# A change to a kernel

A Trainium2 kernel in Tile for eight cores. Each change is traced through the code before it is run; then its result is given, and at the end why.

## The inputs

From the reference program:

~~~python
kernel_name = 'mk_adj_preln_d4_adj_r2_681554'
~~~

The reference program's inputs, by name, type and shape, before any split over the cores:

~~~text
x: bfloat16 [4096, 128]
adj: bfloat16 [4096, 4096]
L0_gnn_kernel: bfloat16 [128, 128]
L0_gnn_bias: bfloat16 [128]
L0_gnn_beta: bfloat16 [4096]
L1_gnn_H_v: bfloat16 [128, 1]
L2_gnn_W: bfloat16 [128, 256]
L2_gnn_b: bfloat16 [128]
L3_gnn_Wq: bfloat16 [128, 128]
L3_gnn_bq: bfloat16 [128]
L3_gnn_Wk: bfloat16 [128, 128]
L3_gnn_bk: bfloat16 [128]
L3_gnn_Wv: bfloat16 [128, 128]
L3_gnn_bv: bfloat16 [128]
L3_gnn_Ws: bfloat16 [128, 128]
L3_gnn_bs: bfloat16 [128]
L3_gnn_Wb: bfloat16 [384, 1]
~~~

## The kernel

This version passes the check below. Lines that stand in the diff are not repeated here, as marked.

~~~python
import concourse.bass as bass
import concourse.tile as tile
from concourse import mybir
from concourse.bass_isa import ReduceOp
BF = mybir.dt.bfloat16
F32 = mybir.dt.float32
I32 = mybir.dt.int32
AF = mybir.ActivationFunctionType
OP = mybir.AluOpType
AX = mybir.AxisListType
PE, DVE, ACT = mybir.EngineType.PE, mybir.EngineType.DVE, mybir.EngineType.Activation
GROUPS = [list(range(8))]
BIG = 3.0e38
DLO, DHI = 1e-30, 1e34
SHARD = ("core_a", "core_b", "hbm")
def input_shard_spec():
    return {"x": (SHARD, None), "adj": (SHARD, None), "L0_gnn_beta": (SHARD,)}
def kernel(tc, ins, outs):
    nc = tc.nc
    ins = {k: v[tuple(slice(None) for _ in v.shape)] for k, v in ins.items()}
    out = outs[0][:, :] if not isinstance(outs[0], bass.AP) else outs[0]
    x, adj = ins["x"], ins["adj"]
    V, S, T, G = nc.vector, nc.scalar, nc.tensor, nc.gpsimd
    ds = bass.ds
    cms = []
    def pool(name, bufs=1):
# ... lines 27 to 33 stand in the diff
                      in_=x.rearrange("(b p i) f -> p b i f", b=2, i=2))
    def load(eng, name, shape, src):
        t = cp.tile(shape, BF, name=name)
        eng.dma_start(out=t[:], in_=src)
        return t
    S.preload_act_table_set("natural_log_exp_and_others")
    kern = load(nc.scalar, "kern", [128, 128], ins["L0_gnn_kernel"])
    adjv = adj.rearrange("(b p i) m -> p b i m", b=2, i=2)
    CH = [(0, c * 1024, 1024) for c in range(4)] + [(1, c * 1024, 1024) for c in range(3)] + [(1, 3072, 512), (1, 3584, 512)]
    adjn = [nat.tile([128, 2, w], BF, name=f"adjn{n}") for n, (_, _, w) in enumerate(CH)]
# ... lines 44 to 50 stand in the diff
                in_=ins["L0_gnn_beta"].rearrange("(b p i) -> p b i", b=2, i=2))
    bias_b = load(nc.gpsimd, "bias_b", [128, 128], ins["L0_gnn_bias"].unsqueeze(0).to_broadcast([128, 128]))
    hv_b = load(nc.gpsimd, "hv_b", [128, 128], ins["L1_gnn_H_v"].rearrange("f o -> o f").to_broadcast([128, 128]))
    ident = cp.tile([128, 128], BF, name="ident")
    V.memset(ident[:], 0.0)
    G.affine_select(out=ident[:], in_=ident[:], compare_op=OP.not_equal, fill=1.0, base=0,
                    pattern=[[-1, 128]], channel_multiplier=1)
    ident32 = cp.tile([128, 128], F32, name="ident32")
    V.tensor_copy(out=ident32[:], in_=ident[:])
    junk = cp.tile([128, 512], BF, name="junk")
    V.memset(junk[:], 0.0)
    eps_t = cp.tile([128, 1], F32, name="eps_t")
    V.memset(eps_t[:], 1e-5)
    pl0 = cp.tile([128, 4, 130], BF, name="pl0")
    all0 = nat.tile([128, 8, 4, 130], BF, name="all0")
    V.memset(pl0[:, :, 128:130], 1.0)
    pl1 = [cp.tile([128, 2, 132], BF, name=f"pl1{b}") for b in range(2)]
    for b in range(2):
        G.memset(pl1[b][:, :, 128:130], 1.0)
    ones32 = cp.tile([128, 32], BF, name="ones32")
    G.memset(ones32[:], 1.0)
    ones_row = cp.tile([1, 128], BF, name="ones_row")
    G.memset(ones_row[:], 1.0)
# ... lines 74 to 106 stand in the diff
            for i, (d, s) in enumerate(pairs):
                incs.append(cc.remote_dma_broadcast_einops(d, s, remote_sem=cc.sems[i], repeat=pat))
            for i, (d, s) in enumerate(pairs):
                cc.wait_inc(cc.sems[i], incs[i], acquire=[d])
    def unsafe(den, n, cnt, tag):
        cl = wp.tile([128, n], F32, name=f"cl{tag}")
# ... lines 113 to 118 stand in the diff
        flagi = wp.tile([1, 1], I32, name=f"flagi{tag}")
        V.tensor_copy(out=flagi[:], in_=flag[:])
        return flagi
    def If(flagi):
        return tc.If(nc.values_load(flagi[:], min_val=0, max_val=4096), preferred_fallthrough_block=False)
    x1 = cp.tile([128, 4, 128], F32, name="x1")
    x2 = cp.tile([128, 4, 128], F32, name="x2")
    x3 = cp.tile([128, 4, 128], F32, name="x3")
    pl2 = [cp.tile([128, 2, 128], BF, name=f"pl2{b}") for b in range(2)]
    base = cp.tile([128, 4, 128], F32, name="base")
    dgb = cp.tile([128, 4, 128], BF, name="dgb")
    order = [(r, j) for b in range(2) for r in range(8) for j in (2 * b, 2 * b + 1)]
    with tc.psum_pool(name="psa", bufs=1) as pa, tc.psum_pool(name="pst", bufs=4) as pt, \
            tc.manual_schedule(engines={PE, ACT}):
        def tq():
            return pt.tile([128, 4, 128], F32, name="tq")
        acc0 = [pa.tile([128, 2, 130], F32, name=f"acc0{b}") for b in range(2)]
        acc1 = [pa.tile([128, 2, 130], F32, name=f"acc1{b}") for b in range(2)]
        def dummy(n):
            for _ in range(n):
                jp = tq()
                T.matmul(jp[:].rearrange("p k n -> p (k n)"), lhsT=junk[:, 0:128], rhs=junk[:], start=True, stop=True)
        def zero(acc, stop=False):
            T.matmul(acc[:].rearrange("p i f -> p (i f)"), lhsT=junk[:, 0:128], rhs=junk[:, 0:260], start=not stop, stop=stop)
        a0 = all0[:].rearrange("p r j f -> p (r j) f")
        def trans(n, acts):
            b, c0, w = CH[n]
            nb, k0 = w // 256, c0 // 128
            src = adjn[n][:].rearrange("p i m -> p (i m)").bitcast(F32).rearrange("p (i m) -> p i m", i=2)
            for i in range(2):
                j = 2 * b + i
                t = tq()
                for k in range(nb):
                    T.transpose(t[:, k, :], src[:, i, k * 128:(k + 1) * 128], ident32[:])
                tb = t[:].rearrange("p k n -> p (k n)").bitcast(BF).rearrange("p (k n i) -> p k i n", n=128, i=2)
                dst = adjT[:, k0:k0 + 2 * nb, j * 128:(j + 1) * 128].rearrange("p (k i) n -> p k i n", i=2)
                (S.copy if acts[i] else V.tensor_copy)(out=dst, in_=tb[:, 0:nb])
        dummy(8)
        h0 = wp.tile([128, 4, 128], BF, name="h")
# ... lines 158 to 173 stand in the diff
        G.tensor_tensor(out=dgb[:], in0=ident[:].unsqueeze(1).to_broadcast([128, 4, 128]),
                        in1=beta[:].unsqueeze(2).to_broadcast([128, 4, 128]), op=OP.mult)
        G.tensor_tensor(out=base[:], in0=xb[:], in1=bias_b[:].unsqueeze(1).to_broadcast([128, 4, 128]), op=OP.add)
        def mm0(n):
            b, c0, w = CH[n]
            for i in range(2):
                j = 2 * b + i
                for kt in range(c0 // 128, (c0 + w) // 128):
                    T.matmul(acc0[b][:, i, 0:129], lhsT=adjT[:, kt, j * 128:(j + 1) * 128], rhs=a0[:, kt, 0:129],
                             start=False, stop=False)
        def fin0(b):
            for i in range(2):
                j = 2 * b + i
                T.matmul(acc0[b][:, i, 0:129], lhsT=dgb[:, j, :], rhs=pl0[:, j, 0:129], start=False, stop=(i == 1))
            rd = wp.tile([128, 2], F32, name=f"rd0{b}")
            V.reciprocal(out=rd[:], in_=acc0[b][:, :, 128])
            for i in range(2):
                V.scalar_tensor_tensor(out=x1[:, 2 * b + i, :], in0=acc0[b][:, i, 0:128], scalar=rd[:, i:i + 1],
                                       in1=base[:, 2 * b + i, :], op0=OP.mult, op1=OP.add)
            return stats(x1[:], (2 * b, 2 * b + 1))
        def post0(b, mv):
            yield from norm_steps(x1[:], [pl1[b][:, i, 0:128] for i in range(2)], (2 * b, 2 * b + 1), mv)
            for i in range(2):
                sc = wp.tile([128, 128], F32, name=f"sc{i}")
# ... lines 198 to 204 stand in the diff
        for n in range(4):
            mm0(n)
        mv = fin0(0)
        trans(4, (1, 0))
        for _ in post0(0, mv):
            pass
        trans(5, (1, 1))
        mm0(4)
        trans(6, (1, 0))
        mm0(5)
        trans(7, (1, 0))
        mm0(6)
        trans(8, (1, 0))
# ... lines 218 to 225 stand in the diff
        w2, wk, wq, wv, ws = lc[:, 0:2, :].rearrange("p a f -> p (a f)"), lc[:, 2, :], lc[:, 3, :], lc[:, 4, :], lc[:, 5, :]
        wb_b = lc[:, 6:9, :].rearrange("p a f -> p (a f)")
        b2, bv, bs = lc[0:1, 9, :], lc[:, 10, :], lc[:, 11, :]
        bq, wbp = lc[:, 12, 0:1], lc[:, 13, 0:2]
        def late_constants():
            V.tensor_copy(out=lc[0:1, :, 0:1], in_=pl1[1][0:1, 0, 0:14].unsqueeze(2))
            for dst, src in ((w2, ins["L2_gnn_W"]), (wk, ins["L3_gnn_Wk"]), (wq, ins["L3_gnn_Wq"]), (wv, ins["L3_gnn_Wv"]),
                             (ws, ins["L3_gnn_Ws"]), (wb_b, ins["L3_gnn_Wb"].rearrange("f o -> o f").to_broadcast([128, 384])),
                             (b2, ins["L2_gnn_b"].unsqueeze(0)), (bv, ins["L3_gnn_bv"].unsqueeze(0).to_broadcast([128, 128])),
                             (bs, ins["L3_gnn_bs"].unsqueeze(0).to_broadcast([128, 128])), (bq, ins["L3_gnn_bq"].unsqueeze(1))):
                nc.sync.dma_start(out=dst, in_=src)
            wbv = ins["L3_gnn_Wb"].rearrange("(g c h) o -> h c (g o)", g=3, h=4)
            for h in range(4):
                for g in range(2):
                    nc.sync.dma_start(out=wbp[32 * h:32 * h + 32, g:g + 1], in_=wbv[h, :, 2 * g:2 * g + 1])
        w2T = cp.tile([128, 2, 128], BF, name="w2T")
        def mm1(e, src, last=False):
            for j in range(4):
                T.matmul(acc1[j // 2][:, j % 2, 0:129], lhsT=e[:, j * 128:(j + 1) * 128], rhs=src[:, 0:129],
                         start=False, stop=last and j % 2 == 1)
        def unit1(n):
            r, jj = order[n]
            kt = 4 * r + jj
            src = all1[jj // 2][:, r, jj % 2, :]
            e = w1.tile([128, 512], BF, name="e")
            S.activation(out=e[:], in_=adjT[:, kt, :], func=AF.Exp, scale=src.bitcast(F32)[:, 65:66])
            V.tensor_tensor(out=e[:], in0=e[:], in1=msk[:, kt, :], op=OP.min)
            mm1(e, src, n == 31)
        chain = post0(1, mv)
        for n in range(32):
            unit1(n)
            if n in (5, 6, 7):
                next(chain, None)
            if n == 8:
                late_constants()
            if n == 26:
                tp2 = tq()
                tp2b = tp2[:, 0, :].bitcast(BF).rearrange("p (i f) -> p i f", i=2)
                for i in range(2):
                    T.transpose(tp2b[:, i, :], w2[:, i * 128:(i + 1) * 128], ident[:])
                V.tensor_copy(out=w2T[:], in_=tp2b)
        dn1 = wp.tile([128, 4], F32, name="dn1")
        rd1 = wp.tile([128, 4], F32, name="rd1")
# ... lines 269 to 288 stand in the diff
                M = fp.tile([128, 512], F32, name="M")
                V.memset(R[:], -BIG)
                def logit(r, j):
                    mn = fp.tile([128, 512], F32, name="mn")
                    a = adjT[:, ds(r * 4 + j, 1), :].rearrange("p k n -> p (k n)")
                    src = all1[j // 2][:, ds(r, 1), j % 2, :].rearrange("p r f -> p (r f)")
                    V.tensor_scalar(out=mn[:], in0=a, scalar1=0.0, scalar2=-1e30, op0=OP.is_equal, op1=OP.mult)
                    V.scalar_tensor_tensor(out=mn[:], in0=a, scalar=src.bitcast(F32)[:, 65:66], in1=mn[:],
                                           op0=OP.mult, op1=OP.add)
                    return mn, src
                with tc.For_i(0, 8, 1) as r:
                    for j in range(4):
                        mn, _ = logit(r, j)
                        V.tensor_max(out=R[:], in0=R[:], in1=mn[:])
                G.partition_all_reduce(M[:], R[:], 128, ReduceOp.max)
                for b in range(2):
                    zero(acc1[b])
                with tc.For_i(0, 8, 1) as r:
                    for j in range(4):
                        mn, src = logit(r, j)
                        V.tensor_sub(out=mn[:], in0=mn[:], in1=M[:])
                        e = fp.tile([128, 512], BF, name="ef")
                        S.activation(out=e[:], in_=mn[:], func=AF.Exp)
                        mm1(e, src)
# ... lines 313 to 328 stand in the diff
                  in_=ident[:].rearrange("p (h c) -> p h c", h=4))
    wAp = cp.tile([128, 1], F32, name="wAp")
    G.tensor_tensor(out=wAp[:], in0=wbp[:, 0:1], in1=wbp[:, 1:2], op=OP.add)
    sel = cp.tile([128, 4], F32, name="sel")
    G.tensor_copy(out=sel[:], in_=ident[:].rearrange("p (h c) -> p h c", h=4)[:, :, 0])
    selb = cp.tile([128, 4], F32, name="selb")
    V.tensor_reduce(out=selb[:], in_=ident[:].rearrange("p (h c) -> p h c", h=4), axis=AX.X, op=OP.add)
    G.tensor_tensor(out=perm[:, 128:132], in0=selb[:], in1=wAp[:].to_broadcast([128, 4]), op=OP.mult)
    bqf = cp.tile([128, 1], F32, name="bqf")
    G.tensor_copy(out=bqf[:], in_=bq)
    wB = cp.tile([128, 128], F32, name="wB")
    G.tensor_tensor(out=wB[:], in0=wb_b[:, 128:256], in1=wb_b[:, 256:384], op=OP.subtract)
    plk = [cp.tile([128, 256], BF, name=f"plk{b}") for b in range(2)]
    plv = [cp.tile([128, 2, 128], BF, name=f"plv{b}") for b in range(2)]
    pl4 = [cp.tile([128, 2, 128], BF, name=f"pl4{b}") for b in range(2)]
    allk = [late.tile([128, 8, 256], BF, name=f"allk{b}") for b in range(2)]
    allv = [late.tile([128, 8, 2, 128], BF, name=f"allv{b}") for b in range(2)]
    all4 = [late.tile([128, 8, 2, 128], BF, name=f"all4{b}") for b in range(2)]
    qT = cp.tile([128, 512], BF, name="qT")
    xr = cp.tile([128, 4, 128], F32, name="xr")
    nz0 = cp.tile([128, 4], F32, name="nz0")
    sm = 1.0 / (32.0 ** 0.5)
    ov = out.rearrange("(r b p i) f -> b p r i f", r=8, b=2, i=2)
    with tc.psum_pool(name="psb", bufs=1) as pa, tc.psum_pool(name="pss", bufs=1) as ps, \
            tc.tile_pool(name="w3", bufs=10) as w3, tc.manual_schedule(engines={PE, ACT}):
        ring, turn = ["s0", "s1", "s2"], 0
        def slot():
            nonlocal turn
            turn += 1
            return ps.tile([128, 2, 512], F32, name=ring[turn % len(ring)])
# ... lines 359 to 365 stand in the diff
                for i in range(2):
# ... lines 367 to 377 stand in the diff
            S.copy(out=aggT[:, 2 * b:2 * b + 2, :].rearrange("p j f -> p (j f)"), in_=agg[b][:, 0:256])
        def ypre(b):
            y = slot()
            for i in range(2):
                T.matmul(y[:, i, 0:128], lhsT=ones_row[:], rhs=b2, start=True, stop=False)
                T.matmul(y[:, i, 0:128], lhsT=h2T[:, 2 * b + i, :], rhs=w2T[:, 0, :], start=False, stop=False)
            return y
        h3 = [wp.tile([128, 2, 128], BF, name=f"h3{b}") for b in range(2)]
        def post2(b, y):
            js = slice(2 * b, 2 * b + 2)
            for i in range(2):
# ... lines 389 to 398 stand in the diff
        def vproj(b):
            vp = bank(1)[:, 0:256].rearrange("p (i f) -> p i f", i=2)
            for i in range(2):
                T.matmul(vp[:, i, :], lhsT=h3T[b][:, i, :], rhs=wv, start=True, stop=True)
            V.tensor_tensor(out=plv[b][:], in0=vp, in1=bv.unsqueeze(1).to_broadcast([128, 2, 128]), op=OP.add)
            gather([(allk[b][:], plk[b][:]), (allv[b][:].rearrange("p r j f -> p r (j f)"), plv[b][:].rearrange("p j f -> p (j f)"))],
                   "R p f -> S p R f")
        def qproj(b):
            qp = slot()[:, 0, 0:256]
            T.matmul(qp, lhsT=wq, rhs=h3T[b][:].rearrange("p j f -> p (j f)"), start=True, stop=True)
            V.tensor_scalar(out=qT[:, 256 * b:256 * b + 256], in0=qp, scalar1=bqf[:], scalar2=None, op0=OP.add)
        def rproj(b):
            js = slice(2 * b, 2 * b + 2)
            rp = slot()[:, 0, 0:256].rearrange("p (i f) -> p i f", i=2)
            for i in range(2):
                T.matmul(rp[:, i, :], lhsT=h3T[b][:, i, :], rhs=ws, start=True, stop=True)
            V.tensor_tensor(out=xr[:, js, :], in0=rp, in1=bs.unsqueeze(1).to_broadcast([128, 2, 128]), op=OP.add)
            for i in range(2):
# ... lines 417 to 429 stand in the diff
        mm2(1, 1, range(2, 8))
# ... lines 431 to 446 stand in the diff
        def zero3(nd, n, stop=False):
            for a in nd:
                T.matmul(a[:, 0:n], lhsT=junk[:, 0:128], rhs=junk[:, 0:n], start=not stop, stop=stop)
        kts = [4 * r + j for r, j in order]
        NP = 6
        pairs = [(kts[2 * n], kts[2 * n + 1]) for n in range(NP)]
        units = [(p, 0) for p in pairs] + [(kt, None) for kt in kts[2 * NP:]] + [(p, 1) for p in pairs]
        es = {}
        def kof(kt, h):
            j = kt % 4
            return allk[j // 2][32 * h:32 * h + 32, kt // 4, (j % 2) * 128:(j % 2) * 128 + 128]
        def raw(what, b, hp):
            s = slot()
            for n, kt in enumerate([what] if b is None else what):
                cols = slice(0, 512) if b is None else half(b)
                w = cols.stop - cols.start
                for i in range(2):
                    h = 2 * hp + i
                    T.matmul(s[:, i, n * w:n * w + w], lhsT=kof(kt, h), rhs=qT[32 * h:32 * h + 32, cols],
                             start=True, stop=True)
            return s
        def half(b):
            return slice(256 * b, 256 * b + 256)
        def scores(u):
            what, b = units[u]
            for hp in range(2):
                s = raw(what, b, hp)
                e = w3.tile([128, 2, 512], BF, name="e3")
                S.activation(out=e[:], in_=s[:], func=AF.Exp, scale=sm)
                m = msk[:, what, :] if b is None else msk[:, what[0]:what[0] + 2, half(b)]
# ... lines 477 to 541 stand in the diff
                M = fp.tile([128, 4, 256], F32, name="M")
                Rf, Mf = (a[:].rearrange("p h n -> p (h n)") for a in (R, M))
                V.memset(R[:], -BIG)
                def dyn(r, j):
                    ss = [slot(), slot()]
                    k = fp.tile([128, 1, 128], BF, name="kc")
                    V.tensor_copy(out=k[:], in_=allk[j // 2][:, ds(r, 1), (j % 2) * 128:(j % 2) * 128 + 128])
                    for h in range(4):
                        T.matmul(ss[h // 2][:, h % 2, 0:256], lhsT=k[32 * h:32 * h + 32, 0, :],
                                 rhs=qT[32 * h:32 * h + 32, half(b)], start=True, stop=True)
                    return [s[:, :, 0:256] for s in ss]
                def kt_of(t, r, j):
                    return t[:, ds(r * 4 + j, 1), half(b)].rearrange("p k n -> p (k n)")
                with tc.For_i(0, 8, 1) as r:
                    for j in range(4):
                        s = dyn(r, j)
                        mn = fp.tile([128, 256], F32, name="mn")
                        V.tensor_scalar(out=mn[:], in0=kt_of(adjT, r, j), scalar1=0.0, scalar2=-BIG,
                                        op0=OP.is_equal, op1=OP.mult)
                        l = fp.tile([128, 4, 256], F32, name="l")
                        for hp in range(2):
                            V.scalar_tensor_tensor(out=l[:, 2 * hp:2 * hp + 2, :], in0=s[hp], scalar=sm,
                                                   in1=mn[:].unsqueeze(1).to_broadcast([128, 2, 256]), op0=OP.mult, op1=OP.add)
                        V.tensor_max(out=R[:], in0=R[:], in1=l[:])
                G.partition_all_reduce(Mf, Rf, 128, ReduceOp.max)
                nd = accumulators(256, [bank(0), bank(1)])
                with tc.For_i(0, 8, 1) as r:
                    for j in range(4):
                        s = dyn(r, j)
                        l = fp.tile([128, 4, 256], F32, name="l")
                        for hp in range(2):
                            h2 = slice(2 * hp, 2 * hp + 2)
                            V.scalar_tensor_tensor(out=l[:, h2, :], in0=s[hp], scalar=sm, in1=M[:, h2, :],
                                                   op0=OP.mult, op1=OP.subtract)
                        e = fp.tile([128, 4, 256], BF, name="ef")
                        S.activation(out=e[:], in_=l[:], func=AF.Exp)
                        V.tensor_tensor(out=e[:], in0=e[:], in1=kt_of(msk, r, j).unsqueeze(1).to_broadcast([128, 4, 256]),
                                        op=OP.min)
                        v = fp.tile([128, 1, 128], BF, name="vc")
                        V.tensor_copy(out=v[:], in_=allv[j // 2][:, ds(r, 1), j % 2, :])
                        av1(nd, slice(0, 256), v[:, 0, :], lambda h: e[:, h, :])
                zero3(nd, 256, stop=True)
                V.tensor_copy(out=flat(oT[b]), in_=nd[0][:, 0:256])
                V.tensor_copy(out=flat(dT[b]), in_=nd[1][:, 0:256])
            tail(b, safe=True)
        def store(b):
            gather([(all4[b][:], pl4[b][:])], "R p j f -> S p R j f")
            for q in range(2):
                (nc.sync, nc.scalar)[q].dma_start(out=ov[b, :, 4 * q:4 * q + 4], in_=all4[b][:, 4 * q:4 * q + 4])
        U = len(units)
# ... lines 592 to 627 stand in the diff
~~~

## The check

Each version is built for the chip and then run in the instruction-level simulator with its race detector on. The run must end, and the outputs must be finite and agree with the reference within bounds. A version can fail by a data race, a semaphore race, a deadlock, NaN or inf, wrong values, a read of memory that it has not written, or a refusal by the build. The simulator fills memory that was never written with NaN and refuses most reads of bytes that still belong to an earlier tile. Tile gives a tile its slot at its first write; tiles of one tag take their slots in the order in which the code first writes them, while other ready work may be reordered; a deadlock over slots is found when the kernel is built.

## Change 1, to the kernel above

~~~diff
--- before.py
+++ after.py
@@ -27,7 +27,7 @@
         cm = tc.tile_pool(name=name, bufs=bufs)
         cms.append(cm)
         return cm.__enter__()
-    cp, bp, wp, w1 = pool("const"), pool("big"), pool("work"), pool("w1", 4)
+    cp, bp, wp, w1 = pool("const"), pool("big"), pool("work"), pool("w1", 8)
     nat = pool("nat")
     xb = cp.tile([128, 4, 128], BF, name="xb")
     nc.sync.dma_start(out=xb[:].rearrange("p (b i) f -> p b i f", i=2),
@@ -44,7 +44,7 @@
     def load_adj(n):
         b, c0, w = CH[n]
         nc.sync.dma_start(out=adjn[n][:], in_=adjv[:, b, :, c0:c0 + w])
-    for n in range(4):
+    for n in range(3):
         load_adj(n)
     beta = cp.tile([128, 4], BF, name="beta")
     nc.gpsimd.dma_start(out=beta[:].rearrange("p (b i) -> p b i", i=2),
@@ -74,33 +74,46 @@
     adjT = bp.tile([128, 32, 512], BF, name="adjT")
     msk = bp.tile([128, 32, 512], BF, name="msk")
     all1 = [bp.tile([128, 8, 2, 132], BF, name=f"all1{b}") for b in range(2)]
-    def stats(xs, js):
-        st = wp.tile([128, len(js), 6], F32, name=f"st{len(js)}")
-        mv = wp.tile([128, len(js), 2], F32, name=f"mv{len(js)}{js[0]}")
+    def stats(xs, js, mv=None):
+        st = wp.tile([128, len(js), 6], F32, name=f"st{len(js)}{js[0]}")
+        if mv is None:
+            mv = wp.tile([128, len(js), 2], F32, name=f"mv{len(js)}{js[0]}")
         for n, j in enumerate(js):
             V.bn_stats(out=st[:, n, :], in_=xs[:, j, :])
             V.bn_aggr(out=mv[:, n, :], in_=st[:, n, :])
         return mv
-    def norm_steps(xs, houts, js, mv):
+    def rstd_of(js, mv, rstd=None):
         k = f"{len(js)}{js[0]}"
         lnv = wp.tile([128, len(js)], F32, name="lnv" + k)
         S.activation(out=lnv[:], in_=mv[:, :, 1], func=AF.Ln, bias=eps_t[:])
         yield
-        rstd = wp.tile([128, len(js)], F32, name="rstd" + k)
+        if rstd is None:
+            rstd = wp.tile([128, len(js)], F32, name="rstd" + k)
         S.activation(out=rstd[:], in_=lnv[:], func=AF.Exp, scale=-0.5)
-        yield
+        return rstd
+    def apply_norm(xs, houts, js, mv, rstd, relu=True):
+        k = f"{len(js)}{js[0]}"
         nb = wp.tile([128, len(js)], F32, name="nb" + k)
         V.scalar_tensor_tensor(out=nb[:], in0=mv[:, :, 0], scalar=-1.0, in1=rstd[:], op0=OP.mult, op1=OP.mult)
         for n, j in enumerate(js):
             if n % 2 == 0:
                 V.tensor_scalar(out=houts[n], in0=xs[:, j, :], scalar1=rstd[:, n:n + 1],
                                 scalar2=nb[:, n:n + 1], op0=OP.mult, op1=OP.add)
-                V.tensor_scalar(out=houts[n], in0=houts[n], scalar1=0.0, scalar2=None, op0=OP.max)
+                if relu:
+                    V.tensor_scalar(out=houts[n], in0=houts[n], scalar1=0.0, scalar2=None, op0=OP.max)
             else:
-                S.activation(out=houts[n], in_=xs[:, j, :], func=AF.Relu, bias=nb[:, n:n + 1], scale=rstd[:, n:n + 1])
-    def norm(xs, houts, js):
-        for _ in norm_steps(xs, houts, js, stats(xs, js)):
-            pass
+                S.activation(out=houts[n], in_=xs[:, j, :], func=AF.Relu if relu else AF.Identity,
+                             bias=nb[:, n:n + 1], scale=rstd[:, n:n + 1])
+    def norm_steps(xs, houts, js, mv, relu=True):
+        rstd = yield from rstd_of(js, mv)
+        yield
+        apply_norm(xs, houts, js, mv, rstd, relu)
+    def run(steps):
+        while True:
+            try:
+                next(steps)
+            except StopIteration as e:
+                return e.value
     def gather(pairs, pat):
         with tc.collective(replica_groups=GROUPS, shared_outs=[d for d, _ in pairs], sems=len(pairs)) as cc:
             incs = []
@@ -113,6 +126,7 @@
         V.tensor_scalar(out=cl[:], in0=den, scalar1=DLO, scalar2=DHI, op0=OP.max, op1=OP.min)
         bad = wp.tile([128, n], BF, name=f"bad{tag}")
         V.tensor_tensor(out=bad[:], in0=cl[:], in1=den, op=OP.not_equal)
+        yield
         T.matmul(cnt, lhsT=ones32[:, 0:1], rhs=bad[:], start=True, stop=True)
         flag = wp.tile([1, 1], F32, name=f"flag{tag}")
         V.tensor_reduce(out=flag[:], in_=cnt, axis=AX.X, op=OP.add)
@@ -158,16 +172,17 @@
         tp = tq()
         tpb = tp[:, 0:2, :].rearrange("p k n -> p (k n)").bitcast(BF).rearrange("p (j n) -> p j n", j=4)
         hT = wp.tile([128, 4, 128], BF, name="hT")
-        norm(xb[:], [h0[:, j, :] for j in range(4)], range(4))
+        run(norm_steps(xb[:], [h0[:, j, :] for j in range(4)], range(4), stats(xb[:], range(4)), False))
         for j in range(4):
             T.transpose(tpb[:, j, :], h0[:, j, :], ident[:])
-        S.copy(out=hT[:], in_=tpb)
-        trans(0, (1, 0))
+        S.activation(out=hT[:, 0:2, :], in_=tpb[:, 0:2, :], func=AF.Relu)
+        V.tensor_scalar(out=hT[:, 2:4, :], in0=tpb[:, 2:4, :], scalar1=0.0, scalar2=None, op0=OP.max)
         g0p = tq()
         for j in range(4):
             T.matmul(g0p[:, j, :], lhsT=hT[:, j, :], rhs=kern[:], start=True, stop=True)
-        V.tensor_copy(out=pl0[:, :, 0:128], in_=g0p[:])
-        for n in range(4, len(CH)):
+        V.tensor_copy(out=pl0[:, 2:4, 0:128], in_=g0p[:, 2:4, :])
+        S.copy(out=pl0[:, 0:2, 0:128], in_=g0p[:, 0:2, :])
+        for n in range(3, len(CH)):
             V.tensor_copy(out=adjn[n][0:1, 0, 0:1], in_=pl0[0:1, 3, 127:128])
             load_adj(n)
         gather([(all0[:], pl0[:])], "R p j f -> S p R j f")
@@ -198,7 +213,7 @@
                 V.scalar_tensor_tensor(out=sc[:], in0=pl1[b][:, i, 0:128], scalar=1.0, in1=hv_b[:], op0=OP.mult,
                                        op1=OP.mult, accum_out=pl1[b][:].bitcast(F32)[:, i, 65:66])
             gather([(all1[b][:].bitcast(I32), pl1[b][:].bitcast(I32))], "R p j f -> S p R j f")
-        for n in range(1, 4):
+        for n in range(4):
             trans(n, (1, 0))
         for a in acc0 + acc1:
             zero(a)
@@ -218,8 +233,8 @@
         mm0(7)
         mm0(8)
         mv = fin0(1)
-        for c in range(8):
-            ks = slice(4 * c, 4 * c + 4)
+        for c in range(16):
+            ks = slice(2 * c, 2 * c + 2)
             V.tensor_scalar(out=msk[:, ks, :], in0=adjT[:, ks, :], scalar1=0.0, scalar2=BIG,
                             op0=OP.not_equal, op1=OP.mult)
         lc = cp.tile([128, 14, 128], BF, name="lc")
@@ -269,20 +284,23 @@
         def den1():
             for b in range(2):
                 V.reciprocal(out=rd1[:, 2 * b:2 * b + 2], in_=acc1[b][:, :, 128])
-        def out1(b):
+        def out1(b, mv=None, rstd=None):
             for i in range(2):
                 j = 2 * b + i
                 V.scalar_tensor_tensor(out=x2[:, j, :], in0=acc1[b][:, i, 0:128], scalar=rd1[:, j:j + 1],
                                        in1=x1[:, j, :], op0=OP.mult, op1=OP.add)
-            norm(x2[:], [pl2[b][:, i, :] for i in range(2)], (2 * b, 2 * b + 1))
+            mv = stats(x2[:], (2 * b, 2 * b + 1), mv)
+            return mv, run(rstd_of((2 * b, 2 * b + 1), mv, rstd))
+        def fin1(b, mv, rstd):
+            apply_norm(x2[:], [pl2[b][:, i, :] for i in range(2)], (2 * b, 2 * b + 1), mv, rstd)
         den1()
         cnt = tq()
         for b in range(2):
             V.tensor_copy(out=dn1[:, 2 * b:2 * b + 2], in_=acc1[b][:, :, 128])
         dummy(2)
-        flag1 = unsafe(dn1[:], 4, cnt[0:1, 0, 0:4], "1")
-        dummy(3)
-        out1(0)
+        flag1 = run(unsafe(dn1[:], 4, cnt[0:1, 0, 0:4], "1"))
+        dummy(2)
+        mv, rstd = out1(0)
         with If(flag1):
             with tc.tile_pool(name="fb1", bufs=1) as fp:
                 R = fp.tile([128, 512], F32, name="R")
@@ -313,16 +331,20 @@
                 for b in range(2):
                     zero(acc1[b], stop=True)
             den1()
-            out1(0)
-        dummy(6)
-        all2 = [None, None]
-        late = None
+            out1(0, mv, rstd)
+        fin1(0, mv, rstd)
+        dummy(4)
+        h2T = cp.tile([128, 4, 128], BF, name="h2T")
+        tp2 = tq()[:, 0, :].bitcast(BF)
+        for i in range(2):
+            T.transpose(tp2[:, i * 128:(i + 1) * 128], pl2[0][:, i, :], ident[:])
+        S.copy(out=h2T[:, 0:2, :].rearrange("p j f -> p (j f)"), in_=tp2)
         nat_cm = cms.pop()
         nat_cm.__exit__(None, None, None)
         late = pool("late")
         all2 = [late.tile([128, 8, 2, 128], BF, name=f"all2{b}") for b in range(2)]
         gather([(all2[0][:], pl2[0][:])], "R p j f -> S p R j f")
-        out1(1)
+        fin1(1, *out1(1))
         gather([(all2[1][:], pl2[1][:])], "R p j f -> S p R j f")
     perm = cp.tile([128, 132], BF, name="perm")
     G.tensor_copy(out=perm[:, 0:128].rearrange("p (c h) -> p h c", h=4),
@@ -359,7 +381,6 @@
         def bank(n):
             return pa.tile([128, 512], F32, name=("num", "dn")[n])
         agg = [bank(b) for b in range(2)]
-        h2T = wp.tile([128, 4, 128], BF, name="h2T")
         aggT = wp.tile([128, 4, 128], BF, name="aggT")
         def mm2(pb, b, rs):
             for r in rs:
@@ -367,11 +388,14 @@
                     T.matmul(agg[b][:, 0:256], lhsT=all2[pb][:, r, i, :],
                              rhs=adjT[:, 4 * r + 2 * pb + i, 256 * b:256 * b + 256],
                              start=(pb == 0 and r == 0 and i == 0), stop=(pb == 1 and r == 7 and i == 1))
-        def transposed(dst, srcs):
+        def transposed(dst, srcs, relu=False):
             t = slot()[:, 0, 0:128].bitcast(BF)
             for i in range(2):
                 T.transpose(t[:, i * 128:(i + 1) * 128], srcs[i], ident[:])
-            V.tensor_copy(out=dst, in_=t)
+            if relu:
+                V.tensor_scalar(out=dst, in0=t, scalar1=0.0, scalar2=None, op0=OP.max)
+            else:
+                V.tensor_copy(out=dst, in_=t)
         def tr2(b):
             transposed(h2T[:, 2 * b:2 * b + 2, :].rearrange("p j f -> p (j f)"), [pl2[b][:, i, :] for i in range(2)])
         def aggcopy(b):
@@ -389,10 +413,10 @@
                 T.matmul(y[:, i, 0:128], lhsT=aggT[:, 2 * b + i, :], rhs=w2T[:, 1, :], start=False, stop=True)
             V.scalar_tensor_tensor(out=x3[:, js, :], in0=y[:, :, 0:128], scalar=0.0, in1=x2[:, js, :], op0=OP.max, op1=OP.add)
             j2 = (2 * b, 2 * b + 1)
-            return norm_steps(x3[:], [h3[b][:, i, :] for i in range(2)], j2, stats(x3[:], j2))
+            return norm_steps(x3[:], [h3[b][:, i, :] for i in range(2)], j2, stats(x3[:], j2), False)
         h3T = [wp.tile([128, 2, 128], BF, name=f"h3T{b}") for b in range(2)]
         def kproj(b):
-            transposed(h3T[b][:].rearrange("p j f -> p (j f)"), [h3[b][:, i, :] for i in range(2)])
+            transposed(h3T[b][:].rearrange("p j f -> p (j f)"), [h3[b][:, i, :] for i in range(2)], True)
             kp = bank(0)[:, 0:256]
             T.matmul(kp, lhsT=wk, rhs=h3T[b][:].rearrange("p j f -> p (j f)"), start=True, stop=True)
             V.tensor_copy(out=plk[b][:], in_=kp)
@@ -417,13 +441,13 @@
                 zt = wp.tile([128, 128], F32, name="zt")
                 V.scalar_tensor_tensor(out=zt[:], in0=xr[:, 2 * b + i, :], scalar=-1.0, in1=wB[:], op0=OP.mult,
                                        op1=OP.mult, accum_out=nz0[:, 2 * b + i:2 * b + i + 1])
-        tr2(0)
+        y0 = ypre(0)
         mm2(0, 0, range(8))
-        y0 = ypre(0)
         mm2(0, 1, range(8))
         tr2(1)
-        mm2(1, 0, range(8))
+        mm2(1, 0, range(4))
         y1 = ypre(1)
+        mm2(1, 0, range(4, 8))
         aggcopy(0)
         mm2(1, 1, range(2))
         steps = post2(0, y0)
@@ -431,16 +455,17 @@
         next(steps)
         next(steps)
         aggcopy(1)
-        next(steps, None)
+        run(steps)
         steps = post2(1, y1)
         kproj(0)
         vproj(0)
         qproj(0)
-        for _ in steps:
-            pass
+        run(steps)
         kproj(1)
         vproj(1)
         qproj(1)
+        rproj(0)
+        rproj(1)
         def accumulators(n, nd):
             zero3(nd, n)
             return nd
@@ -477,65 +502,75 @@
                 ev = e[:] if b is None else e[:].rearrange("p i (k n) -> p i k n", k=2)
                 V.tensor_tensor(out=ev, in0=ev, in1=m.unsqueeze(1).to_broadcast([128, 2] + list(m.shape[1:])), op=OP.min)
                 es[u, hp] = e
-        def av1(nd, cols, vw, eh):
+        def av1(nd, cols, vw, eh, last=False):
             for a in range(2):
                 for h in range(4):
                     hs = slice(32 * h, 32 * h + 32)
-                    T.matmul(nd[a][hs, cols], lhsT=vw[:, hs] if a == 0 else ones32[:], rhs=eh(h), start=False, stop=False)
+                    T.matmul(nd[a][hs, cols], lhsT=vw[:, hs] if a == 0 else ones32[:], rhs=eh(h),
+                             start=False, stop=last)
         def vof(kt):
             return allv[kt % 4 // 2][:, kt // 4, kt % 2, :]
         def av(u, nd, cols=None):
             what, b = units[u]
             if b is None:
-                av1(nd, slice(0, 512), vof(what), lambda h: es[u, h // 2][:, h % 2, :])
+                av1(nd, slice(0, 512), vof(what), lambda h: es[u, h // 2][:, h % 2, :], u == F)
             else:
                 for n in range(2):
-                    av1(nd, cols, vof(what[n]), lambda h: es[u, h // 2][:, h % 2, half(n)])
+                    av1(nd, cols, vof(what[n]), lambda h: es[u, h // 2][:, h % 2, half(n)], u == U - 1 and n == 1)
         oT = [wp.tile([128, 2, 128], BF, name=f"oT{b}") for b in range(2)]
         dT = [wp.tile([128, 2, 128], F32, name=f"dT{b}") for b in range(2)]
-        dn3 = [wp.tile([128, 2, 4], F32, name=f"dn3{b}") for b in range(2)]
         part = [wp.tile([128, 256], F32, name=f"part{a}") for a in range(2)]
         def flat(t):
             return t[:].rearrange("p j f -> p (j f)")
-        def tail(b, safe=False):
+        tmp = {}
+        def tail(b, safe=False, between=None):
             js = slice(2 * b, 2 * b + 2)
-            d8 = bank(1)
-            dnat = d8[:, 0:8].rearrange("p (i h) -> p i h", i=2)
+            dt = bank(1)
+            d8 = dt[:].rearrange("p (i h c) -> p i h c", i=4, h=4)[:, 0:2, :, 0]
             o = bank(0)[:, 0:264].rearrange("p (i f) -> p i f", i=2)
             for i in range(2):
-                T.matmul(dnat[:, i, :], lhsT=dT[b][:, i, :], rhs=sel[:], start=True, stop=True)
+                T.transpose(dt[:, i * 128:(i + 1) * 128], dT[b][:, i, :], ident32[:])
             for i in range(2):
                 T.matmul(o[:, i, :], lhsT=oT[b][:, i, :], rhs=perm[:], start=True, stop=True)
             rd = wp.tile([128, 2, 4], F32, name=f"rd{b}")
             if safe:
-                V.tensor_scalar(out=dn3[b][:], in0=dnat, scalar1=1e-30, scalar2=None, op0=OP.max)
-                V.reciprocal(out=rd[:], in_=dn3[b][:])
+                V.tensor_scalar(out=rd[:], in0=d8, scalar1=1e-30, scalar2=None, op0=OP.max)
+                V.reciprocal(out=rd[:], in_=rd[:])
             else:
-                V.reciprocal(out=rd[:], in_=dnat)
+                V.reciprocal(out=rd[:], in_=d8)
+                dn3 = wp.tile([128, 2, 4], F32, name=f"dn3{b}")
+                V.tensor_copy(out=dn3[:], in_=d8)
+                check = unsafe(dn3[:].rearrange("p i h -> p (i h)"), 8, dt[0:1, 256:264], f"3{b}")
+                next(check)
             zh = wp.tile([128, 2, 4], F32, name=f"zh{b}")
             z = wp.tile([128, 2], F32, name=f"z{b}")
-            bt = wp.tile([128, 2], F32, name=f"bt{b}")
+            if not safe:
+                tmp[b] = (wp.tile([128, 2], F32, name=f"bt{b}"), wp.tile([128, 2, 128], F32, name=f"d{b}"),
+                          wp.tile([128, 2, 128], F32, name=f"t4{b}"))
+            bt, d, t = tmp[b]
             for i in range(2):
                 V.scalar_tensor_tensor(out=zh[:, i, :], in0=o[:, i, 128:132], scalar=1.0, in1=rd[:, i, :], op0=OP.mult,
                                        op1=OP.mult, accum_out=z[:, i:i + 1])
             for i in range(2):
                 S.activation(out=bt[:, i:i + 1], in_=z[:, i:i + 1], func=AF.Exp, scale=-1.0,
                              bias=nz0[:, 2 * b + i:2 * b + i + 1])
-            flag = None if safe else unsafe(d8[:, 0:8], 8, d8[0:1, 16:24], f"3{b}")
             u = wp.tile([128, 2, 128], F32, name=f"u{b}")
             V.tensor_tensor(out=u[:].rearrange("p j (c h) -> p j c h", h=4),
                             in0=o[:, :, 0:128].rearrange("p j (c h) -> p j c h", h=4),
                             in1=rd[:].unsqueeze(2).to_broadcast([128, 2, 32, 4]), op=OP.mult)
-            d = wp.tile([128, 2, 128], F32, name=f"d{b}")
-            t = wp.tile([128, 2, 128], F32, name=f"t4{b}")
-            (G if b == 0 else V).tensor_tensor(out=d[:], in0=xr[:, js, :], in1=u[:], op=OP.subtract)
+            if between is not None:
+                between()
+            flag = None if safe else run(check)
+            G.tensor_tensor(out=d[:], in0=xr[:, js, :], in1=u[:], op=OP.subtract)
+            V.tensor_add(out=t[:], in0=x3[:, js, :], in1=u[:])
+            return flag
+        def tail_end(b):
+            bt, d, t = tmp[b]
             V.tensor_scalar(out=bt[:], in0=bt[:], scalar1=1e38, scalar2=1.0, op0=OP.min, op1=OP.add)
             V.reciprocal(out=bt[:], in_=bt[:])
-            V.tensor_add(out=t[:], in0=x3[:, js, :], in1=u[:])
             for i in range(2):
                 V.scalar_tensor_tensor(out=pl4[b][:, i, :], in0=d[:, i, :], scalar=bt[:, i:i + 1], in1=t[:, i, :],
                                        op0=OP.mult, op1=OP.add)
-            return flag
         def again(b):
             with tc.tile_pool(name=f"fb3{b}", bufs=1) as fp:
                 R = fp.tile([128, 4, 256], F32, name="R")
@@ -592,36 +627,40 @@
         F = U - 1 - NP
         scores(0)
         scores(1)
-        rproj(0)
-        rproj(1)
         nd = accumulators(512, [bank(0), bank(1)])
         for u in range(2, F + 3):
             scores(u)
             av(u - 2, nd, slice(0, 256) if u - 2 < NP else None)
-        zero3(nd, 512, stop=True)
         V.tensor_copy(out=flat(dT[0]), in_=nd[1][:, half(0)])
         V.tensor_copy(out=flat(oT[0]), in_=nd[0][:, half(0)])
         for a in range(2):
             V.tensor_copy(out=part[a][:], in_=nd[a][:, half(1)])
+        scores(F + 3)
         s2 = slot()
         ring.remove(ring[turn % 3])
         nd = accumulators(256, [s2[:, a, :] for a in range(2)])
-        for u in range(F + 3, U):
+        av(F + 1, nd, slice(0, 256))
+        for u in range(F + 4, U - 2):
             scores(u)
             av(u - 2, nd, slice(0, 256))
-            if u == U - 2:
-                flag0 = tail(0)
+        scores(U - 2)
+        def rest():
+            scores(U - 1)
+            av(U - 4, nd, slice(0, 256))
+        flag0 = tail(0, between=rest)
+        av(U - 3, nd, slice(0, 256))
         with If(flag0):
             again(0)
+        tail_end(0)
         av(U - 2, nd, slice(0, 256))
         av(U - 1, nd, slice(0, 256))
-        zero3(nd, 256, stop=True)
         V.tensor_add(out=flat(dT[1]), in0=part[1][:], in1=nd[1][:, 0:256])
         V.tensor_add(out=flat(oT[1]), in0=part[0][:], in1=nd[0][:, 0:256])
         flag1 = tail(1)
-        store(0)
         with If(flag1):
             again(1)
+        tail_end(1)
+        store(0)
         store(1)
     for cm in reversed(cms):
         cm.__exit__(None, None, None)
~~~

### Trace

1. The hunks, in order.
   - w1 goes from 4 to 8 buffers.
   - Three adj chunks are loaded early and the rest after pl0.
   - `stats`, `rstd_of`, `apply_norm`, `norm_steps` and `run` are split out, with tags st40, st20 and st22.
   - `unsafe` becomes a generator.
   - Relu moves from h0 to the hT evacuation, which is shared by ACT and DVE, as is pl0. `trans(0)` moves after the gather.
   - msk is built in 16 pieces.
   - `out1` and `fin1` are split around the If. h2T moves to cp and its first half is filled early, through a tq bank.
   - y0 moves first and mm2(1,0) is cut in two. h3's relu moves to its transpose, and `rproj` moves earlier.
   - `av1` gets `last`, and the closing `zero3` calls go.
   - `tail` transposes dT instead of multiplying by sel; `tail_end` is split off with `tmp`.
   - Units, slots and stores near the end are reordered.

2. Does w1 still fit? Tag e is 1 KiB, so growth is 4 KiB. A late-phase estimate: big 72, late 32, w3 20, fb3 about 16, w1 8, const and work about 45. That is roughly 193 KiB against about 208 KiB, so the margin exceeds 5 KiB.

3. Do the generators keep their yield counts? Old `norm_steps` yielded after Ln and after rstd. Now `rstd_of` yields once after Ln and returns rstd, then `norm_steps` yields once. `next(chain, None)` at n = 5, 6, 7 gives Ln, rstd, then apply and gather. For post2(0), two `next(steps)` and then `run(steps)` finish it. `return e.value` carries rstd and flagi out.

4. adj loads: chunk 3 now joins `V.tensor_copy(out=adjn[n][0:1, 0, 0:1], in_=pl0[0:1, 3, 127:128])`. The byte read is in pl0[:, 2:4], written by the DVE copy just above; the DMA is tracked as a later writer of the same tile, and `trans(3)` reads it afterwards. `trans(0)` under `for n in range(4)` needs adjn[0], loaded at the start. No cycle arises: pl0 does not depend on adjT.

5. hT: ACT reads tpb[:, 0:2] and DVE tpb[:, 2:4], one bank. The Trainium skill's PSUM page says two engines on one bank × quadrant collide, reads included. Both go through the same tile tp, and Tile serializes same-bank accesses of two engines within a tensor; g0p is covered likewise. All four j of hT and of pl0 are written. Rounding to bf16 and then relu equals relu and then rounding, so values agree. `AF.Identity` is a filler in every activation set according to the ScalarE page, so the preloaded set serves.

6. out1 and the If. Outside, `mv, rstd = out1(0)` makes mv20 and rstd20. Inside, `out1(0, mv, rstd)` rewrites those same tiles along with x2. `fin1(0, mv, rstd)` after the If reads whichever were last written. st20 and lnv20 are allocated again inside, but their earlier readers are all issued before. A possible trap is a new tile inside the If that the outside never sees; the passed arguments remove it. For b = 1, `fin1(1, *out1(1))` uses acc1[1] and rd1 after the fallback's `den1()`.

7. h2T: its half 0:2 is written by `S.copy(out=h2T[:, 0:2, :]...)` from transposes of pl2[0] that follow fin1(0). `tr2(1)` writes 2:4 before `ypre(1)`. `ypre(0)` therefore reads written bytes. The four dummy tiles have no reader, so the tq slot comes free. Removed `all2 = [None, None]` and `late = None` are reassigned before use, and `cms.pop()` still pops nat, the last pool in `cms` so far.

8. Slots in the second block: y0 turn 1 is s1, tr2(1) turn 2 is s2, y1 turn 3 is s0. kproj(0) turn 4 takes s1 after post2(0) has read y0. qproj(0) is turn 5, kproj(1) turn 6 on s0 after post2(1), qproj(1) 7, rproj 8 and 9. agg banks: aggcopy(0) and aggcopy(1) precede kproj's bank(0) and vproj's bank(1). mm2(1,0) in rows 0..3 then 4..7 covers all eight before aggcopy(0).

9. Units: U = 6 + 20 + 6 = 32, F = 25. The loop runs scores 2..27 and av 0..25; then scores(28) ends at turn 9 + 58 = 67. `s2 = slot()` is turn 68, and 68 % 3 = 2, giving "s2"; `ring.remove(ring[turn % 3])` removes that same name. The ring becomes s0, s1. scores(29) takes turns 69 (s1) and 70 (s0), scores(30) 71 and 72, scores(31) 73 and 74. Then av(26); scores(29), av(27); scores(30); in `rest` scores(31), av(28); then av(29), the If, av(30), av(31). Every unit 26..31 is consumed once. Live e3 tiles peak at units 28..31, eight of ten.

10. Could PE and ACT lock up around tail(0)? PE: raw 30, transposes, o matmuls, raw 31, av(28), the cnt matmul. ACT: exp 30, the two bt exps, exp 31. Raw 31 waits for exp 30, ahead of bt on ACT; bt waits for z, which needs only o and rd; o is ahead of raw 31 on PE. Nothing points back. dt stays live until the flag reduce, and nothing in `rest` asks for bank(0) or bank(1).

11. Accumulation without closing `zero3`: the opening `start=True` matmul still clears and sets all columns, and av adds with start=False. `last` is true at u == F, and at u == U - 1 with n == 1, for all four quadrants and both tiles, on the final matmul of each. The Trainium skill states that last_mm has no observable effect on hardware; the kernel already closes acc0 with one partial slice. `F` and `U` are bound before the first `av` call. The fallback keeps `zero3(nd, 256, stop=True)`.

12. tail's layout: the transpose gives dt[n, 128i + p] = dT[p, i, n]. The view `(i h c)` with c = 32 at index 0 reads column 128i + 32h, the row sel used to choose. dT, ident32 and dt are all F32. cnt uses columns 256:264, outside the data; its flag clears bits, not data. dn3 is an SBUF copy, so the compare has no PSUM operand. GpSimd's d reads xr and u, both SBUF.

13. tmp: tail makes bt, d, t; again's `tail(b, safe=True)` rewrites the same tiles; `tail_end` runs after the If and writes pl4 once. In-place bt updates therefore happen once, on the current exponent. rd0, zh0, u0 reallocate only after their readers in the first tail. nd in `rest` binds the s2 accumulators; again's nd is its own local, in num and dn, so s2 survives the fallback. Both `store` calls follow `tail_end(1)`.

14. Weighing: no fault was found. The riskiest new access is the strided d8 read of the transposed denominators, closed by the layout in step 12 and by `T.transpose(dt[:, i * 128:(i + 1) * 128], dT[b][:, i, :], ident32[:])`. Next is the changed group closing, covered by step 11. The forecast is a pass.

Verdict before the run: it passes the check (chance of passing: 85 in 100).

### Result

The version passed the check.

## Why change 1 passed

A near version deadlocked:

~~~text
concourse.bass_interp.DeadlockException: Deadlock detected!
Tile mv20_951 (needed by I-953, InstBNStatsAggregate from kernel.py::82) is waiting for a slot of tag 'mv20' (without tag= or offset=, a tile's tag is its name) of pool 'work' (bufs=1); all of that tag's slots are held by mv20_830.
If the tiles on a line above must be live at the same time, raise bufs= for their tag or give some of them another tag.
Core 0, ins I-957, InstActivation from kernel.py::87 deadlocked waiting for instruction I-953, InstBNStatsAggregate from kernel.py::82 to complete in instruction I-957
[cut]
~~~

From that version to this one:

~~~diff
--- before.py
+++ after.py
@@ -75,17 +75,19 @@
     msk = bp.tile([128, 32, 512], BF, name="msk")
     all1 = [bp.tile([128, 8, 2, 132], BF, name=f"all1{b}") for b in range(2)]
-    def stats(xs, js):
-        st = wp.tile([128, len(js), 6], F32, name=f"st{len(js)}")
-        mv = wp.tile([128, len(js), 2], F32, name=f"mv{len(js)}{js[0]}")
+    def stats(xs, js, mv=None):
+        st = wp.tile([128, len(js), 6], F32, name=f"st{len(js)}{js[0]}")
+        if mv is None:
+            mv = wp.tile([128, len(js), 2], F32, name=f"mv{len(js)}{js[0]}")
         for n, j in enumerate(js):
             V.bn_stats(out=st[:, n, :], in_=xs[:, j, :])
             V.bn_aggr(out=mv[:, n, :], in_=st[:, n, :])
         return mv
-    def rstd_of(js, mv):
+    def rstd_of(js, mv, rstd=None):
         k = f"{len(js)}{js[0]}"
         lnv = wp.tile([128, len(js)], F32, name="lnv" + k)
         S.activation(out=lnv[:], in_=mv[:, :, 1], func=AF.Ln, bias=eps_t[:])
         yield
-        rstd = wp.tile([128, len(js)], F32, name="rstd" + k)
+        if rstd is None:
+            rstd = wp.tile([128, len(js)], F32, name="rstd" + k)
         S.activation(out=rstd[:], in_=lnv[:], func=AF.Exp, scale=-0.5)
         return rstd
@@ -283,11 +285,11 @@
             for b in range(2):
                 V.reciprocal(out=rd1[:, 2 * b:2 * b + 2], in_=acc1[b][:, :, 128])
-        def out1(b):
+        def out1(b, mv=None, rstd=None):
             for i in range(2):
                 j = 2 * b + i
                 V.scalar_tensor_tensor(out=x2[:, j, :], in0=acc1[b][:, i, 0:128], scalar=rd1[:, j:j + 1],
                                        in1=x1[:, j, :], op0=OP.mult, op1=OP.add)
-            mv = stats(x2[:], (2 * b, 2 * b + 1))
-            return mv, run(rstd_of((2 * b, 2 * b + 1), mv))
+            mv = stats(x2[:], (2 * b, 2 * b + 1), mv)
+            return mv, run(rstd_of((2 * b, 2 * b + 1), mv, rstd))
         def fin1(b, mv, rstd):
             apply_norm(x2[:], [pl2[b][:, i, :] for i in range(2)], (2 * b, 2 * b + 1), mv, rstd)
@@ -330,7 +332,5 @@
                     zero(acc1[b], stop=True)
             den1()
-            mv2, rstd2 = out1(0)
-            V.tensor_copy(out=mv[:], in_=mv2[:])
-            V.tensor_copy(out=rstd[:], in_=rstd2[:])
+            out1(0, mv, rstd)
         fin1(0, mv, rstd)
         dummy(4)
~~~

The riskiest place was the second `out1(0)`, inside `with If(flag1)`. Pool `work` has one buffer per tag, and `fin1(0, mv, rstd)` after the arm still reads the first call's `mv` and `rstd`. A second tile of either tag could get its slot only after a read that stands later in the code.

The near version did this: its arm called `mv2, rstd2 = out1(0)`, whose `stats` made a new tile, and only then copied the result back with `V.tensor_copy(out=mv[:], in_=mv2[:])`. The message names mv20_951, needed by I-953, as waiting for tag 'mv20' held by mv20_830. The holder is likely the tile of the `out1(0)` before the If. `rstd` would likely block the same way (not run).

The passing version calls `out1(0, mv, rstd)`. With `if mv is None:` and `if rstd is None:` no new tile of either tag is made, and the arm rewrites the ones already held. `st20` and `lnv20` are made anew there, but nothing after the arm reads their first tiles.

The tail follows the same pattern: `bt`, `d` and `t` sit in `tmp[b]` and `tail_end(b)` reads them after the arm.

The rule, that a tile holds its tag's slot until its last access, comes from the message and the allocator.

On a chip. No chip run of this version is shown, and a pass in the simulator leaves that open.

The trace in hindsight. The forecast was right. Step 6 decided it: it found that the call inside the arm rewrites the same `mv` and `rstd` tiles, and that `st20` and `lnv20` have no later reader. It described the trap as stale values, though, and never named the held slot that the near version's deadlock shows. Step 13 covers the twin case in `tmp`. Step 14 ranked the strided `d8` read above this place.

Step 2 rested on a guess, "const and work about 45", which was not summed. The pass settles, for the simulator, the fit in space, the slot order of step 9, the PE and ACT order of step 10 and the group closing of step 11.

To carry over. When a helper that allocates tiles from a one-buffer pool is called again inside a conditional arm, check for each tag whether the first call's tile is still accessed after the arm. If it is, the second call must write that same tile, or its new tile needs another tag or a raised `bufs=`, with the result copied back inside the arm.
